# A change to a kernel

A Trainium2 kernel in raw Bass. Each change is traced through the code before it is run; then its result is given, and at the end why.

## The inputs

From the reference program:

~~~python
kernel_name = 'mk_decoder_preln_d1_seqx_r4_0ad0e3'
~~~

The reference program's inputs, by name, type and shape:

~~~text
x: float32 [8, 512, 256]
ctx_512: float32 [8, 512, 128]
L0_attn_W_qkv: float32 [768, 256]
L0_attn_b_qkv: float32 [768]
L0_attn_W_out: float32 [256, 256]
L0_attn_b_out: float32 [256]
L0_xattn_Wk: float32 [256, 256]
L0_xattn_bk: float32 [256]
L0_xattn_Wq: float32 [256, 256]
L0_xattn_bq: float32 [256]
L0_xattn_Wv: float32 [256, 256]
L0_xattn_bv: float32 [256]
L0_xattn_Wck: float32 [128, 256]
L0_xattn_bck: float32 [256]
L0_xattn_Wcq: float32 [256, 256]
L0_xattn_bcq: float32 [256]
L0_xattn_Wcv: float32 [128, 256]
L0_xattn_bcv: float32 [256]
L0_xattn_Wp: float32 [256, 256]
L0_xattn_bp: float32 [256]
L0_ffn_Wg: float32 [256, 16]
L0_ffn_w1: float32 [16, 256, 1024]
L0_ffn_w2: float32 [16, 1024, 256]
~~~

## The kernel

This version passes the check below. Parts that the changes do not touch are left out, as marked.

~~~python
from contextlib import ExitStack
import numpy as np
import concourse.bass as bass
from concourse import mybir
F32 = mybir.dt.float32
F16 = mybir.dt.float16
BF16 = mybir.dt.bfloat16
U32 = mybir.dt.uint32
ALU = mybir.AluOpType
ACT = mybir.ActivationFunctionType
AX_X = mybir.AxisListType.X
P = 128
NB, T, D, DC = 8, 512, 256, 128
H, HD = 16, 16
TT = T // P
FT = D // P
GH = 4
# ... lines 18 to 22 left out
E, CAP, F = 16, NB * T // 16, 1024
FF = F // P
PART = 64
STACK = 3 * HD
MROWS = STACK + 2
PAIRS = H // 2
S_BANKS = ((1, 2), (0, 1), (2, 0)) * 10 + ((1, 2), (1, 0))
WSCALE = 16.0
MSCALE = 1024.0
# ... lines 32 to 42 left out
class Body:
    def __init__(self, kind, prev, nxt, nx2, n, dn=0, route=False):
        self.kind, self.prev, self.nxt, self.nx2, self.route = kind, prev, nxt, nx2, route
# ... lines 46 to 49 left out
        self.ln_steps = (2, 4, 5, 6) if kind else (2, 3, 4, 5)
        self.route_steps = (11, 14, 16, 17) if kind else (12, 13, 14, 15)
        self.chain_slots = (22, 23, 24, 25, 26) if kind else (22, 23, 23, 25, 25)
        self.recip_slot, self.norm_slot = (7, 9) if kind else (5, 6)
        self.load_slots = ((2, 3, 6, 7, 8, 9, 10, 11) if nxt == "A" else (1, 2, 3, 6, 7, 8, 9, 10)) if kind else (2, 2, 3, 3, 4, 4, 5, 5)
# ... lines 55 to 61 stand in the diff
            else self.base[sem] + k
    def batch(self, ahead=0):
        n = self.n + ahead
        if n < NB:
            return n + self.dn * self.i if self.dn else n
        b = (n - NB) // 2
        return b + (self.dn // 2) * self.i if self.dn else b
    def counts(self):
# ... lines 70 to 86 left out
        ln = int(self.nx2 in ("A", "B"))
        rt = int(self.route)
        c["bn_done"] = c["ln_var"] = c["ln_rstd"] = c["ln_out"] = ln + rt
        c["ln_step"] = 3 * (ln + rt)
        c["x_bias"] = ln
        c["xT_out"] = c["xT_lo"] = 2 * ln
        c["ctx_in"] = 16 * int(self.nx2 == "C")
        c["ctxT_out"] = c["ctxT_lo"] = int(self.nx2 == "C")
        rope = 4 * int(self.nx2 == "A")
        for s in ("rope_in", "rope_cos", "rope_sin", "rope_out"):
            c[s] = rope
        c["swap_in_0"] = c["swap_in_1"] = 16 * rope
        c["hi_out"] = c["lo_out"] = 4 if self.nx2 else 0
        c["parts_stored"] = 128 if self.nx2 else 0
        c["stack_in"] = 16 * len(LOADS) if prep else 0
        c["v_out"] = 4 if prep else 0
        c["x_out"] = 2 if self.fin else 0
        c["zT_out"] = 2 * rt
        c["route_dve"] = ROUTE_STEPS * rt
# ... lines 106 to 110 left out
    def av(self, t):
        kind = self.kind if t >= 3 else self.prev
# ... lines 113 to 116 left out
        first = q_from(kind, unit % 8 // 2)
# ... lines 118 to 120 left out
        return sum(self.av(i) is not None for i in range(t + 1))
    def jobs(self):
        out = []
        if self.nxt:
            out += [(0 if self.kind else 2, "v", 0), (2 if self.kind else 4, "v", 1), (29, "negmax", 0)]
        if self.kind:
# ... lines 127 to 133 stand in the diff
            out += [(7, "ctxT", 0), (9, "proj", 0), (11, "proj", 1), (14, "proj", 2), (17, "proj", 3)]
        if self.fin:
            out += [(25 if self.nx2 == "A" else 24, "out", 0), (28, "out", 1)] if self.kind else [(8, "out", 0), (9, "out", 1)]
        if self.route:
            out += [(19, "zT", 0), (20, "zT", 1), (22, "logits", 0), (25, "count", 0)]
# ... lines 139 to 146 stand in the diff
            return "negmax_rows", (j if j else 4) if self.kind else 1
        return {"xT": ("xT_lo", j + 1), "ctxT": ("ctxT_lo", 1), "zT": ("zT_out", j + 1), "v": ("v_out", 2 * j + 2),
                "out": ("x_out", j + 1), "logits": ("route_dve", 2),
                "count": ("route_dve", 12)}[name]
# ... lines 151 to 153 left out
def plan():
    blocks = [
# ... lines 156 to 161 left out
        (1, [Body("B", "A", "C", "B", 8)]),
        (1, [Body("C", "B", "B", "C", 9)]),
        (1, [b for n in range(10, 22, 2) for b in (Body("B", "C", "C", "B", n), Body("C", "B", "B", "C", n + 1, route=True))]),
        (1, [Body("B", "C", "C", None, 22)]),
        (1, [Body("C", "B", None, None, 23, route=True)]),
# ... lines 167 to 172 stand in the diff
            for s, k in b.counts().items():
                b.base[s] = total.get(s, 0) + cycle.get(s, 0)
# ... lines 175 to 191 left out
def need(eng, sem, value):
    if not isinstance(value, int) or value > 0:
        eng.wait_ge(sem, value)
def build(nc, a):
    blocks, total = plan()
    ctx = ExitStack()
    with ctx:
        def sb(name, shape, dt):
            return ctx.enter_context(nc.sbuf_tensor(name, shape, dt))
        def sem(name):
            return ctx.enter_context(nc.semaphore(name))
# ... lines 203 to 206 left out
        psS = ctx.enter_context(nc.psum_tensor("psS", [P, RING_S, T], F32))
        psK = ctx.enter_context(nc.psum_tensor("psK", [P, RING_K, T], F32))
        psO = ctx.enter_context(nc.psum_tensor("psO", [P, T], F32))
        psM = ctx.enter_context(nc.psum_tensor("psM", [P, T], F32))
        X = sb("X", [P, NB, TT * D], F32)
        stack = sb("stack", [P, 2, 2, PAIRS * T], F16)
        spare = sb("spare", [P, 8192], F32)
        probs = sb("probs", [P, P_RING, 2, T], F32)
        V = sb("V", [P, 2, TT, H * 2 * HD], F32)
        parts = sb("parts", [P, 2, FT, 2, T], F16)
        xn = sb("xn", [P, TT, D], F32)
        xT = sb("xT", [P, 2, FT, T], F16)
        U = sb("U", [P, 2, T], F32)
# ... lines 220 to 229 left out
        shared = sb("shared", [P, 3072 + 1536], F32)
        rope_cs = shared[:, 0:1024].rearrange("p (s t) -> p s t", s=2)
# ... lines 232 to 237 stand in the diff
        ctxT = shared[:, 1536:2048].bitcast(F16).rearrange("p (a t) -> p a t", a=2)
        zT = shared[:, 2048:3072].rearrange("p (f t) -> p f t", f=FT)
# ... lines 240 to 265 left out
        raw_qkv = raw[:, 0:1536].rearrange("p (k n) -> p k n", k=FT)
# ... lines 267 to 274 left out
        zeros = spare[:, 0:2048]
        mconst = spare[0:2, 2048:2048 + PAIRS * T // 2].bitcast(F16)
# ... lines 277 to 287 left out
        psH = [psS[:, 0, :], psS[:, 1, :], psS[:, 2, :], psK[:, 0, :]]
        psY = [psK[:, 1, :], psK[:, 2, :]]
        psR = [psO[:, :], psM[:, :]]
# ... lines 291 to 298 stand in the diff
                                            for n in ("ew1_in", "ew2_in", "rows_in"))
        rowsT_done, rows_hi, rows_lo, hid_done, hid_hi, hid_lo, y_done, y_out, w1_hi, w1_lo, w2_hi, w2_lo = (
            sem(n) for n in ("rowsT_done", "rows_hi", "rows_lo", "hid_done", "hid_hi", "hid_lo", "y_done", "y_out",
                             "w1_hi", "w1_lo", "w2_hi", "w2_lo"))
        back_in, put_done = ([sem(f"{n}_{c}") for c in range(2)] for n in ("back_in", "put_done"))
# ... lines 304 to 312 left out
        def product(out, left, right, ks):
            steps = [(k, x, y) for k in ks for x, y in products]
            for k, x, y in steps:
                mm = nc.tensor.matmul(out, left(x, k), right(y, k), start=(k, x, y) == steps[0], stop=(k, x, y) == steps[-1])
            return mm
        def stack_of(parity, q_or_k):
            return stack[:, parity, q_or_k, :].rearrange("p (h t) -> p h t", h=PAIRS)
# ... lines 320 to 328 stand in the diff
            return t // 8 - 1 if b.kind and t > 2 and t % 8 == 2 else None
        def expert_hi(act, e, c, loaded, which):
# ... lines 331 to 338 left out
        block = ctx.enter_context(nc.Block())
        @block.sync
# ... lines 341 to 357 stand in the diff
                    sp.dma_start(raw_x[:, j, :, :], a[name].rearrange("(k p) n -> p k n", p=P)).then_inc(w_in, 16)
                sp.dma_start(raw_c[:, 0, :], a["L0_xattn_Wck"]).then_inc(w_in, 16)
                sp.dma_start(raw_c[:, 1, :], a["L0_xattn_Wcv"]).then_inc(w_in, 16)
                sp.dma_start(raw_p, a["L0_xattn_Wp"].rearrange("(k p) n -> p k n", p=P)).then_inc(w_in, 16)
                sp.dma_start(wg[:, :, :], a["L0_ffn_Wg"].rearrange("(k p) n -> p k n", p=P)).then_inc(w_in, 16)
            rows_flat, back_flat = (d.rearrange("(p r) d -> p (r d)", p=P) for d in (rows_dram, back_dram))
            def clear(k):
                dst = rows_flat if k < 16 else back_flat
                n = 512 if k < 32 else 64
                sp.dma_start(dst[:, 512 * (k % 16 if k < 32 else 16):][:, 0:n], zeros[:, 0:n]).then_inc(rows_zero, 16)
            for b in stretches(sp, blocks):
# ... lines 369 to 380 stand in the diff
                            for hh in range(2):
                                sp.dma_start(stack[PART * hh + STACK:PART * hh + MROWS, par, 1, :], mconst).then_inc(stack_set, 16)
                    if b.route and t == 14:
                        need(sp, s["x_out"], b.at("x_out", 2 if b.fin else 0))
                        gb = b.batch(-1) if b.kind is None else b.batch(-2)
                        sp.dma_start(a["out"][bass.ds(gb, 1)].rearrange("o (t p) d -> p (o t) d", p=P),
                                     X[:, bass.ds(gb, 1), :].rearrange("p o (t d) -> p (o t) d", t=TT)).then_inc(s["x_stored"], 16)
                    if t == 0 and b.nx2 == "C":
                        need(sp, s["ctxT_out"], b.at("ctxT_out"))
                        if b.n == 7:
                            sp.wait_ge(s["lo_out"], b.at("lo_out"))
                        sp.dma_start(ctx_sb, a["ctx"][bass.ds(b.batch(2), 1)].rearrange("o (t p) c -> p (o t) c", p=P)
                                     ).then_inc(s["ctx_in"], 16)
                    for slot, name, g in jobs:
                        if name == "negmax" and t == slot:
                            sp.wait_ge(s["negmax_rows"], b.at("negmax_rows", g if b.kind and g else (4 if b.kind else 1)))
                            for part in range(2):
                                sp.dma_start(stack_of(b.parity if g else np_, 0)[STACK + part::PART, 2 * g:2 * g + 2, :],
# ... lines 399 to 408 stand in the diff
                        mine = t > 2
                        k = (1 if b.prev else 0) + g + 1 if mine else 1
# ... lines 411 to 413 left out
                        for ft in range(FT):
                            sp.dma_start(packed[2 * HD * g:2 * HD * (g + 1), ft, :],
                                         U[PART * ft + HD:PART * ft + 3 * HD, g % 2, :]).then_inc(s[f"packed_{g % 2}"], 16)
                            sp.dma_start(sums[PART * ft + HD * g:PART * ft + HD * (g + 1), :],
                                         U[PART * ft:PART * (ft + 1):3 * HD, g % 2, :]).then_inc(s[f"packed_{g % 2}"], 16)
# ... lines 419 to 436 left out
                    for slot, name, j in jobs:
# ... lines 438 to 444 stand in the diff
                                             parts[:, qk, ft, half, :]).then_inc(s["parts_stored"], 16)
# ... lines 446 to 478 left out
        def _(pe):
# ... lines 480 to 482 left out
            def keep_last(b, name, j):
# ... lines 484 to 489 left out
                if (name, j) == ("zT", 0):
# ... lines 491 to 493 left out
            def spare_bank(b, t):
# ... lines 495 to 506 stand in the diff
                for t in range(SLOTS):
                    av = b.av(t)
                    if av:
                        prev, unit, q0, q1, first = av
# ... lines 511 to 518 left out
                        for i in range(GH):
                            mm = nc.tensor.matmul(psO[32 * i:32 * i + 32, q0:q1], v_of(par)[:, kt, 2 * g + i % 2 + PAIRS * (i // 2), :],
# ... lines 521 to 554 left out
                    def exponents():
# ... lines 556 to 565 left out
                        for hh in range(2):
                            rows = slice(PART * hh, PART * hh + MROWS)
                            mm = nc.tensor.matmul(psK[:, banks[hh], q0:T], stack_of(b.parity, 1)[rows, hp, kt * P:(kt + 1) * P],
# ... lines 569 to 572 left out
                        if b.kind == "B":
# ... lines 574 to 577 left out
                            for hh in range(2):
                                rows = slice(PART * hh, PART * (hh + 1))
                                mm = nc.tensor.matmul(psK[:, banks[hh], q0:q0 + P], unit_b[rows, :], mask_k[rows, :], start=False,
                                                      stop=True, skip_group_check=True)
                                mm.then_inc(s["scores_k"], 1)
# ... lines 583 to 586 left out
                    for idx, (slot, name, j) in enumerate(jobs):
                        if slot != t:
                            continue
# ... lines 590 to 596 stand in the diff
                            route = name == "zT"
                            ln_no = int(b.nx2 in ("A", "B")) + 1 if route else 1
                            pe.wait_ge(s["ln_out"], b.at("ln_out", ln_no))
                            for tt in range(TT):
                                mm = nc.tensor.transpose(bank[:, tt * P:(tt + 1) * P], xn[:, tt, j * P:(j + 1) * P], ident)
                        elif name == "ctxT":
                            pe.wait_ge(s["ctx_in"], b.at("ctx_in", 16))
                            for tt in range(TT):
                                mm = nc.tensor.transpose(psM[:, tt * P:(tt + 1) * P], ctx_sb[:, tt, :], ident)
                        elif name == "proj":
                            ft, qk = j // 2, j % 2
                            if j == 0 and b.nx2 != "C":
                                pe.wait_ge(s["xT_lo"], b.at("xT_lo", 2))
                                if b.n < 0:
                                    pe.wait_ge(w_lo, 1)
                            if b.nx2 == "C" and qk == 1:
                                pe.wait_ge(s["ctxT_lo"], b.at("ctxT_lo", 1))
                                mm = product(psM[:, :], lambda x, k: wc[:, 0, x, ft * P:(ft + 1) * P],
                                             lambda y, k: ctxT[:, y, :], range(1))
                            else:
                                def w(x, k):
# ... lines 618 to 624 stand in the diff
                                out = psM[:, i * D:(i + 1) * D]
                                if b.nxt == "C":
                                    mm = product(out, lambda x, k: ctxT[:, x, tt * P:(tt + 1) * P], lambda y, k: wc[:, 1, y, :],
                                                 range(1))
                                    continue
                                mm = product(out, lambda x, k: xT[:, x, k, tt * P:(tt + 1) * P],
                                             lambda y, k: wqkv[:, y, k, 2 * D:3 * D] if b.nxt == "A" else wx[:, 2, y, k, :],
                                             range(FT))
                        elif name == "negmax":
# ... lines 634 to 636 left out
                            mm = nc.tensor.transpose(psM[0:TT * GH, 0:P], negmax[:, g % 2, :], ident)
                        elif name == "out":
                            pe.wait_ge(s["attn_out"], b.at("attn_out", FT if b.n == 24 else 1))
                            w = wo1 if b.fin == "A" else wp
                            for i in range(2):
                                tt = 2 * j + i
                                mm = product(bank[:, i * D:(i + 1) * D], lambda x, k: attn[:, x, k, tt * P:(tt + 1) * P],
                                             lambda y, k: w[:, y, k, :], range(FT))
                        elif name == "logits":
                            pe.wait_ge(s["zT_out"], b.at("zT_out", 2))
                            pe.wait_ge(w_in, 16 * 9)
                            for tt in range(TT):
                                for k in range(FT):
                                    mm = nc.tensor.matmul(psM[:, tt * E:(tt + 1) * E], zT[:, k, tt * P:(tt + 1) * P],
# ... lines 651 to 676 left out
            def hidden(e, c):
                pe.wait_ge(w1_lo, e + 1)
                pe.wait_ge(rows_lo, e + 1)
                for f2 in range(FF // 2):
                    need(pe, hid_lo, e * 4 + f2 - 3)
                    for i in range(2):
                        f = 2 * f2 + i
                        mm = product(psH[f2][:, i * CAP:(i + 1) * CAP], lambda x, k: w1_parts[c][:, x, k, f * P:(f + 1) * P],
                                     lambda y, k: rowsT[c][:, y, k, :], range(FT))
                    mm.then_inc(hid_done, 1)
            def output(e, c, free):
# ... lines 688 to 690 left out
                for st in range(2):
                    mm = product(psY[c][:, st * D:(st + 1) * D], lambda x, f: hT[c][:, x, f, st * P:(st + 1) * P],
# ... lines 693 to 711 left out
            output(E - 2, 0, E - 3)
            output(E - 1, 1, E - 2)
# ... lines 714 to 725 stand in the diff
                if b.n == 0:
# ... lines 727 to 733 stand in the diff
                    if b.n == 24 and t == b.attn_slot:
                        for ft in range(FT):
                            act.wait_ge(s["attn_sum"], b.at("attn_sum", ft + 1))
                            nc.scalar.copy(attn[:, 0, ft, :], recipB[:, ft, :]).then_inc(s["attn_hi"], 1)
                    elif b.fin and t == b.attn_slot:
                        act.wait_ge(*((s["attn_mul"], b.at("attn_mul", 1)) if b.fin == "A" else
                                      (s["attn_sum"], b.at("attn_sum", 1))))
                        need(act, s["x_out"], b.at("x_out"))
                        nc.scalar.copy(attn[:, 0, :, :], recipB[:, :, :]).then_inc(s["attn_hi"], 1)
# ... lines 743 to 769 left out
                    for idx, (slot, name, j) in enumerate(jobs):
                        if slot == t and name in ("xT", "zT", "ctxT", "proj", "negmax"):
                            act.wait_ge(s["jobs_done"], b.at("jobs_done", idx + 1))
                            if name == "xT":
                                need(act, s["v_out"], b.at("v_out"))
                                nc.scalar.copy(xT[:, 0, j, :], psM[:, :]).then_inc(s["xT_out"], 1)
                            elif name == "zT":
                                nc.scalar.copy(zT[:, j, :], job_bank(b, name, j)).then_inc(s["zT_out"], 1)
                            elif name == "ctxT":
                                nc.scalar.copy(ctxT[:, 0, :], psM[:, :]).then_inc(s["ctxT_out"], 1)
                            elif name == "proj":
# ... lines 781 to 788 stand in the diff
                                        need(act, s["parts_stored"], b.at("parts_stored"))
                                    nc.scalar.activation(parts[:, qk, ft, 0, :], psM[:, :], ACT.Identity, bias=bias
                                                         ).then_inc(s["hi_out"], 1)
                            else:
# ... lines 793 to 795 left out
                                nc.scalar.mul(mrows[:, 0, :], psM[0:TT * GH, 0:P], 1.0 / MSCALE).then_inc(s["negmax_hi"], 1)
                        if name == "proj" and b.nx2 == "A" and t == slot + (5 if b.n < 0 else 7):
# ... lines 798 to 804 stand in the diff
            def rows_high(e, c):
                act.wait_ge(rowsT_done, e + 1)
                need(act, hid_done, e * 4 - 4)
                nc.scalar.copy(rowsT[c][:, 0, :, :], psR[c].rearrange("p (m s) -> p m s", m=FT)).then_inc(rows_hi, 1)
# ... lines 809 to 814 left out
            def step(e, c, loaded, ahead=True):
# ... lines 816 to 834 left out
        def _(dve):
# ... lines 836 to 847 left out
            def layernorm(b, batch, t, steps, k):
                if t in steps[0:2]:
                    for tt in (0, 1) if t == steps[0] else (2, 3):
                        o = nc.vector.bn_stats(stats[:, tt, :], X[:, bass.ds(batch, 1), tt * D:(tt + 1) * D].rearrange("p o d -> p (o d)"))
                if t == steps[1]:
                    o.then_inc(s["bn_done"], 1)
                    need(dve, s["bn_done"], b.at("bn_done", k))
                    mean_e, ss_e, mean_o, ss_o = (stats[:, :, c] for c in (1, 2, 4, 5))
                    nc.vector.tensor_tensor(lnt[:, 0, :], mean_e, mean_o, ALU.add)
                    nc.vector.tensor_tensor(lnt[:, 1, :], mean_e, mean_o, ALU.subtract)
                    nc.vector.tensor_tensor(lnt[:, 2, :], ss_e, ss_o, ALU.add).then_inc(s["ln_step"], 1)
                    dve.wait_ge(s["ln_step"], b.at("ln_step", 3 * k - 2))
                    nc.vector.tensor_tensor(lnt[:, 3, :], lnt[:, 1, :], lnt[:, 1, :], ALU.mult).then_inc(s["ln_step"], 1)
                    nc.vector.tensor_scalar(lnt[:, 5, :], lnt[:, 0, :], 0.5, None, ALU.mult)
                    dve.wait_ge(s["ln_step"], b.at("ln_step", 3 * k - 1))
                    nc.vector.scalar_tensor_tensor(out=lnt[:, 4, :], in0=lnt[:, 3, :], scalar=D / 4.0, in1=lnt[:, 2, :],
                                                   op0=ALU.mult, op1=ALU.add).then_inc(s["ln_step"], 1)
                    dve.wait_ge(s["ln_step"], b.at("ln_step", 3 * k))
                    nc.vector.tensor_scalar(lnt[:, 6, :], lnt[:, 4, :], 1.0 / D, LN_EPS, ALU.mult, ALU.add
                                            ).then_inc(s["ln_var"], 1)
                if t in steps[2:4]:
                    dve.wait_ge(s["ln_rstd"], b.at("ln_rstd", k))
                    need(dve, s["scattered"], b.at("scattered"))
                    need(dve, s["xT_out"], b.at("xT_out", 2 * (k - 1)))
                    for tt in (0, 1) if t == steps[2] else (2, 3):
                        o = nc.vector.tensor_scalar(xn[:, tt, :], X[:, bass.ds(batch, 1), tt * D:(tt + 1) * D].rearrange("p o d -> p (o d)"),
                                                    lnt[:, 5, tt:tt + 1], rstd[:, tt:tt + 1], ALU.subtract, ALU.mult)
                if t == steps[3]:
                    o.then_inc(s["ln_out"], 1)
            for b in stretches(dve, blocks):
# ... lines 878 to 880 left out
                for t in range(SLOTS):
# ... lines 882 to 903 left out
                    if b.n == 24 and t == 5:
# ... lines 905 to 911 left out
                        for ft in range(FT):
                            nc.vector.tensor_tensor(recipB[:, ft, :], attn_b[:, ft, :], recipB[:, ft, :], ALU.add
                                                    ).then_inc(s["attn_sum"], 1)
                        for ft in range(FT):
                            dve.wait_ge(s["attn_hi"], b.at("attn_hi", ft + 1))
                            nc.vector.tensor_tensor(attn[:, 1, ft, :], recipB[:, ft, :], attn[:, 0, ft, :], ALU.subtract
# ... lines 918 to 932 stand in the diff
                        lo, hi = slice(0, PART), slice(PART, P)
# ... lines 934 to 943 left out
                        nc.vector.memset(mask_q[hi, hi], NEG).then_inc(cst_set, 1)
# ... lines 945 to 961 stand in the diff
                            continue
                        done = b.at("jobs_done", idx + 1)
                        if name == "proj" and b.nx2 != "A":
                            ft, qk = j // 2, j % 2
                            dve.wait_ge(s["hi_out"], b.at("hi_out", j + 1))
                            nc.vector.scalar_tensor_tensor(
                                out=parts[:, qk, ft, 1, :], in0=psM[:, :],
                                scalar=bias_qk[:, 2 * "ABC".index(b.nx2) + qk, ft:ft + 1], in1=parts[:, qk, ft, 0, :],
                                op0=ALU.add, op1=ALU.subtract).then_inc(s["lo_out"], 1)
# ... lines 971 to 1071 left out
            def step(e, c, loaded, put):
# ... lines 1073 to 1081 left out
            with dve.Fori(0, E // 2 - 2) as i:
                step(i * 2 + 3, 1, i * 16 + 32, i * 32 + 32)
                step(i * 2 + 4, 0, i * 16 + 32, i * 32 + 32)
            relu_low(E - 1, 1)
            for c in range(2):
                result(E - 2 + c, c, 16 * (E // 2), 16 * (E - 2))
# ... lines 1088 to 1097 stand in the diff
            for b in stretches(pool, blocks):
# ... lines 1099 to 1106 stand in the diff
                        need(pool, s["ln_out"], b.at("ln_out", 1))
                        xs = X[:, bass.ds(b.batch(2), 1), :].rearrange("p o (t d) -> p (o t) d", t=TT)
                        bo = bias_o[:, 0 if b.nx2 == "A" else 1, None, :].to_broadcast([P, TT, D])
                        nc.gpsimd.tensor_tensor(xs, xs, bo, ALU.add).then_inc(s["x_bias"], 1)
                    if t == b.norm_slot and b.prev and b.kind:
# ... lines 1112 to 1114 left out
                        nc.gpsimd.tensor_tensor(attn_b if b.prev == "B" else recipB[:, :, :], packed[:, :, :],
                                                recipB[:, :, :], ALU.mult).then_inc(s["attn_mul"], 1)
                        if b.prev == "C":
                            pool.wait_ge(s["attn_mul"], b.at("attn_mul", 1))
                            nc.gpsimd.tensor_tensor(recipB[:, :, :], attn_b, recipB[:, :, :], ALU.add
                                                    ).then_inc(s["attn_sum"], 1)
                    if b.fin and b.kind and t == b.attn_slot + 1:
                        pool.wait_ge(s["attn_hi"], b.at("attn_hi", 1))
# ... lines 1123 to 1145 stand in the diff
                    if b.route and t == 15:
                        need(pool, s["back_scattered"], b.at("back_scattered"))
                        need(pool, s["x_out"], b.at("x_out", 2 if b.fin else 0))
                        gb = b.batch(-1) if b.kind is None else b.batch(-2)
                        nc.gpsimd.tensor_copy(back[:, :, 0:D], X[:, bass.ds(gb, 1), :].rearrange("p o (t d) -> p (o t) d", t=TT)
                                              ).then_inc(s["back_set"], 1)
                    if b.route and t == b.scatter_slots[0]:
                        pool.wait_ge(s["index_out"], b.at("index_out", 1))
                        nc.gpsimd.tensor_tensor(back[:, :, D], rs[:, 3, :], gate_scale[:, :], ALU.mult).then_inc(s["gate_set"], 1)
# ... lines 1155 to 1191 left out
    before = (i[:, None] < i[None, :]).astype(np.float32)
# ... lines 1193 to 1199 left out
    rope = np.stack([np.cos(freqs)[:, col].T, np.sin(freqs)[:, col].T * np.where(i % 2, 1, -1)[:, None]]).astype(np.float32)
# ... lines 1201 to 1207 left out
    consts, rope = _constants()
# ... lines 1209 to 1224 left out
~~~

## The check

Each version is built for the chip and then run in the instruction-level simulator with its race detector on. The run must end, and the outputs must be finite and agree with the reference within bounds. A version can fail by a data race, a semaphore race, a deadlock, NaN or inf, wrong values, a read of memory that it has not written, or a refusal by the build. The simulator fills memory that was never written with NaN and refuses most reads of bytes that still belong to an earlier tile. The race detector takes semaphore waits and drains, with what follows from them, as order. Queue order serves between TensorE's matmuls and transposes, except in the row-tile case below; on another engine it does not order a compute instruction's write after an earlier compute instruction's read, whatever the distance. It also counts as data races, when nothing orders them, two engines on one PSUM bank and 32-partition quadrant, reads included; two matmuls from different row tiles of one tiling mode into one bank and quadrant; and two Pool instructions in which different Q7 cores both read or both write the same 16 partitions, the cores being counted from each operand's start partition. A wait on an engine's compute instruction covers its earlier compute instructions. Most reads of SBUF or PSUM bytes last written under another tensor's name are refused, padding included.

## Change 1, to the kernel above

~~~diff
--- before.py
+++ after.py
@@ -55,7 +55,7 @@
         self.warm_job = WARM_JOB.get(kind, {})
         self.warm_end = WARM_END.get(kind if route else (kind or "") + (nx2 or ""), {})
         self.warm_rows = {16: 3} if kind == "B" else {0: 3}
-        self.n, self.dn = n, dn
+        self.n, self.dn, self.ahead = n, dn, None
         self.base, self.stride, self.i = {}, {}, 0
     def at(self, sem, k=0):
         return self.base[sem] + self.i * self.stride.get(sem, 0) + k if self.stride.get(sem, 0) \
@@ -127,7 +127,7 @@
             out += [(5, "negmax", 1), (13, "negmax", 2), (21, "negmax", 3)]
         if self.nx2 == "A":
             out += [(6 if self.n < 0 else 7, "xT", 0), (7 if self.n < 0 else 9, "xT", 1)]
-            out += [({-2: 9, -1: 17}[self.n] + 2 * j if self.n < 0 else 11 + 4 * j, "proj", j) for j in range(4)]
+            out += [(9 + 2 * j if self.n < 0 else 11 + 4 * j, "proj", j) for j in range(4)]
         if self.nx2 == "B":
             out += [(8, "xT", 0), (10, "xT", 1), (14, "proj", 0), (16, "proj", 1), (18, "proj", 2), (22, "proj", 3)]
         if self.nx2 == "C":
@@ -139,8 +139,10 @@
         return sorted(out, key=lambda j: j[0])
     def freed(self, idx):
         if idx < 0:
-            return ("rope_in" if self.n < 0 else "negmax_rows" if self.kind else "route_dve"), 0
+            return ("jobs_done" if self.n == -2 else "rope_in" if self.n < 0 else "negmax_rows" if self.kind else "route_dve"), 0
         _, name, j = self.jobs()[idx]
+        if name == "proj" and self.n < 0:
+            return "rope_in", 1
         if name == "proj":
             return ("rope_in" if self.nx2 == "A" else "lo_out"), j + 1
         if name == "negmax":
@@ -167,6 +169,8 @@
         (1, [Body(None, "C", None, None, 24, route=True)]),
     ]
     total = {}
+    for (_, (first,)), (_, (second,)) in (blocks[0:2],):
+        first.ahead = second
     for times, bodies in blocks:
         cycle = {}
         for b in bodies:
@@ -232,6 +236,8 @@
         rope_x = shared[:, 1024:2048].rearrange("p (s t) -> p s t", s=2)
         rope_s = shared[:, 2048:3072].rearrange("p (s t) -> p s t", s=2)
         rope_c = xn[:, :, :].rearrange("p (s k) d -> p s (k d)", s=2)
+        first_x = spare[:, 4096:6144].rearrange("p (s t) -> p s t", s=4)
+        first_s = spare[:, 6144:8192].rearrange("p (s t) -> p s t", s=4)
         wqkv = shared[:, 3072:4608].bitcast(F16).rearrange("p (a k n) -> p a k n", a=2, k=FT)
         attn_b = shared[:, 0:1024].rearrange("p (f t) -> p f t", f=FT)
         ctx_sb = shared[:, 1024:1536].rearrange("p (t c) -> p t c", t=TT)
@@ -291,8 +297,8 @@
         back_sb = [probs[:, c, :, :].rearrange("p h t -> p (h t)")[:, 0:2 * (D + 2)].rearrange("p (s d) -> p s d", s=2)
                    for c in range(2)]
         s = {name: sem(name) for name in total}
-        x0_in, x1_in, x_in, w_in, wqkv_in, bias_in, cst_in, w_hi, w_lo = (
-            sem(n) for n in ("x0_in", "x1_in", "x_in", "w_in", "wqkv_in", "bias_in", "cst_in", "w_hi", "w_lo"))
+        x0_in, x1_in, x_in, w_in, raw_in, wqkv_in, bias_in, cst_in, w_hi, w_lo = (
+            sem(n) for n in ("x0_in", "x1_in", "x_in", "w_in", "raw_in", "wqkv_in", "bias_in", "cst_in", "w_hi", "w_lo"))
         rows_zero, spare_set, stack_set, cst_set, v_ones, misc_set = (
             sem(n) for n in ("rows_zero", "spare_set", "stack_set", "cst_set", "v_ones", "misc_set"))
         ew1_in, ew2_in, rows_in = ([sem(f"{n}_{c}") for c in range(2)]
@@ -320,9 +326,15 @@
         def v_of(parity):
             return V[:, parity, :, :].rearrange("p k (h c) -> p k h c", h=H)
         def job_bank(b, name, j):
+            if b.n < 0 and name == "proj" and j:
+                return psK[:, j - 1, :]
             if b.n == 24 and name in ("out", "zT"):
                 return {("out", 0): psM[:, :], ("out", 1): psK[:, 0, :], ("zT", 0): psK[:, 1, :], ("zT", 1): psK[:, 2, :]}[name, j]
             return psM[:, :]
+        def rope_bufs(b, j):
+            if b.n < 0:
+                return first_x[:, j, :], first_s[:, j, :], U[:, j % 2, :]
+            return rope_x[:, j % 2, :], rope_s[:, j % 2, :], rope_c[:, j % 2, :]
         def evacuated(b, t):
             if t == 2 and b.prev:
                 return NG - 1
@@ -341,17 +353,16 @@
         def _(sp):
             sp.dma_start(X[:, 0, :].rearrange("p (t d) -> p t d", t=TT),
                          a["x"][0].rearrange("(t p) d -> p t d", p=P)).then_inc(x0_in, 16)
-            sp.dma_start(raw_qkv, a["W_qkv_T"].rearrange("(k p) n -> p k n", p=P)).then_inc(wqkv_in, 16)
+            sp.dma_start(raw_qkv, a["W_qkv_T"].rearrange("(k p) n -> p k n", p=P)).then_inc(raw_in, 16)
+            sp.dma_start(X[:, 1, :].rearrange("p (t d) -> p t d", t=TT),
+                         a["x"][1].rearrange("(t p) d -> p t d", p=P)).then_inc(x1_in, 16)
             for j, src in enumerate((a["L0_attn_b_out"], a["L0_xattn_bp"])):
                 sp.dma_start(bias_o[:, j, :], src.rearrange("(o n) -> o n", o=1).to_broadcast([P, D])).then_inc(bias_in, 16)
             for j, src in enumerate((a["L0_attn_b_qkv"][2 * D:3 * D], a["L0_xattn_bv"], a["L0_xattn_bcv"])):
                 sp.dma_start(bias_v[:, j, :], src.rearrange("(o n) -> o n", o=1).to_broadcast([P, D])).then_inc(bias_in, 16)
-            sp.dma_start(X[:, 1, :].rearrange("p (t d) -> p t d", t=TT),
-                         a["x"][1].rearrange("(t p) d -> p t d", p=P)).then_inc(x1_in, 16)
-            def load_rest():
-                for n in range(2, NB):
-                    sp.dma_start(X[:, n, :].rearrange("p (t d) -> p t d", t=TT),
-                                 a["x"][n].rearrange("(t p) d -> p t d", p=P)).then_inc(x_in, 16)
+            def load_x(n):
+                sp.dma_start(X[:, n, :].rearrange("p (t d) -> p t d", t=TT),
+                             a["x"][n].rearrange("(t p) d -> p t d", p=P)).then_inc(x_in, 16)
             def load_weights():
                 sp.dma_start(raw_o, a["W_out_T"].rearrange("(k p) n -> p k n", p=P)).then_inc(w_in, 16)
                 for j, name in enumerate(("L0_xattn_Wq", "L0_xattn_Wk", "L0_xattn_Wv", "L0_xattn_Wcq")):
@@ -369,12 +380,13 @@
                 np_ = 1 - b.parity
                 jobs = b.jobs()
                 for t in range(SLOTS):
-                    if b.n == -1 and t == 0:
+                    if b.n == -2 and t == 0:
                         load_weights()
                     if b.n == 0 and t == 0:
                         sp.wait_ge(w_lo, 5)
-                    if b.n == -1 and t == 3:
-                        load_rest()
+                    for n, at, slot in ((2, -1, 17), (3, -1, 18), (4, 0, 12), (5, 0, 23), (6, 1, 12), (7, 1, 23)):
+                        if (b.n, t) == (at, slot):
+                            load_x(n)
                     if b.n == -1 and t == 4:
                         sp.wait_ge(spare_set, 2)
                         for par in range(2):
@@ -399,10 +411,11 @@
                                              mrows[:, part, :]).then_inc(s[f"negmax_in_{g % 2}"], 16)
                     for slot, name, j in jobs:
                         if name == "proj" and b.nx2 == "A" and t == slot:
-                            need(sp, s["lo_out"], b.at("lo_out", j - 1))
+                            need(sp, s["lo_out"], b.at("lo_out", j - (3 if b.n < 0 else 1)))
                             sp.wait_ge(s["rope_in"], b.at("rope_in", j + 1))
+                            rx, rs_, _ = rope_bufs(b, j)
                             for o in range(2):
-                                sp.dma_start(rope_s[o::2, j % 2, :], rope_x[1 - o::2, j % 2, :]).then_inc(s[f"swap_in_{j % 2}"], 16)
+                                sp.dma_start(rs_[o::2, :], rx[1 - o::2, :]).then_inc(s[f"swap_in_{j % 2}"], 16)
                     ago = {2: 0, 16: 6, 24: 6, 30: 4}.get(t)
                     g = evacuated(b, t - ago) if ago is not None else None
                     if g is not None:
@@ -438,7 +451,7 @@
                         if name != "proj":
                             continue
                         ft, qk = j // 2, j % 2
-                        if t == (slot + 6 if b.n < 0 else (22, 25, 30, 31)[j] if b.nx2 == "A" else slot + 2):
+                        if t == (slot + 7 if b.n < 0 else (22, 25, 30, 31)[j] if b.nx2 == "A" else slot + 2):
                             sp.wait_ge(s["lo_out"], b.at("lo_out", j + 1))
                             for half in range(2):
                                 sp.dma_start(parts_dram[b.parity, qk, ft, 1 - half if qk else half].rearrange("d (h t) -> h d t", h=PAIRS),
@@ -495,12 +508,13 @@
                 need(pe, s["exp_done"], b.at("exp_done", 2 * t))
                 return psK[:, 3 - sum(S_BANKS[t]), :]
             pe.wait_ge(cst_in, 16)
-            pe.wait_ge(wqkv_in, 16 * 8)
             for b in stretches(pe, blocks):
                 np_ = 1 - b.parity
                 if b.n == -1:
                     pe.wait_ge(cst_set, 15)
+                    pe.wait_ge(s["rope_in"], b.at("rope_in"))
                 if b.n == 0:
+                    pe.wait_ge(s["rope_in"], b.at("rope_in"))
                     pe.wait_ge(v_ones, 2)
                     pe.wait_ge(w_lo, 5)
                 jobs = b.jobs()
@@ -590,7 +604,7 @@
                         if b.n == 24:
                             keep_last(b, name, j)
                         freed = b.freed(idx - 1)
-                        if b.n != 24 or (name, j) not in (("out", 1), ("zT", 1)):
+                        if not (b.n < 0 and name == "proj" and j) and (b.n != 24 or (name, j) not in (("out", 1), ("zT", 1))):
                             need(pe, s[freed[0]], b.at(*freed))
                         bank = job_bank(b, name, j)
                         if name == "xT" or name == "zT":
@@ -618,7 +632,7 @@
                                     if b.nx2 == "A":
                                         return wqkv[:, x, k, qk * D + ft * P:qk * D + (ft + 1) * P]
                                     return wx[:, 3 if b.nx2 == "C" else qk, x, k, ft * P:(ft + 1) * P]
-                                mm = product(psM[:, :], w, lambda y, k: xT[:, y, k, :], range(FT))
+                                mm = product(bank, w, lambda y, k: xT[:, y, k, :], range(FT))
                         elif name == "v":
                             for i in range(2):
                                 tt = 2 * j + i
@@ -714,12 +728,13 @@
         @block.scalar
         def _(act):
             act.dma_start(consts[:, :], a["consts"]).then_inc(cst_in, 16)
-            act.dma_start(rope_cs, a["rope"].rearrange("s p t -> p s t")).then_inc(wqkv_in, 16)
             for j, name in enumerate(("A_bq", "A_bk", "L0_xattn_bq", "L0_xattn_bk", "L0_xattn_bcq", "L0_xattn_bck")):
                 src = a["L0_attn_b_qkv"][D * j:D * (j + 1)] if j < 2 else a[name]
                 with nc.allow_non_contiguous_dma("a bias per feature, once"):
                     act.dma_start(bias_qk[:, j, :], src.rearrange("(f p) -> p f", p=P)).then_inc(wqkv_in, 16)
-            act.wait_ge(wqkv_in, 16 * 8)
+                if j == 1:
+                    act.dma_start(rope_cs, a["rope"].rearrange("s p t -> p s t")).then_inc(wqkv_in, 16)
+            act.wait_ge(raw_in, 16)
             nc.scalar.mul(to_split[0][0][0], to_split[0][0][1], WSCALE).then_inc(w_hi, 1)
             for b in stretches(act, blocks):
                 np_ = 1 - b.parity
@@ -727,7 +742,9 @@
                     act.wait_ge(w_lo, 5)
                 jobs = b.jobs()
                 for t in range(SLOTS):
-                    if b.n == -1 and t == 9:
+                    if b.n == -2 and t == 9:
+                        act.wait_ge(wqkv_in, 16 * 7)
+                    if b.n == -1 and t == 17:
                         act.wait_ge(w_in, 16 * 9)
                         for dst, src in to_split[1][0:4]:
                             nc.scalar.mul(dst, src, WSCALE).then_inc(w_hi, 1)
@@ -781,8 +798,8 @@
                                 ft, qk = j // 2, j % 2
                                 bias = bias_qk[:, 2 * "ABC".index(b.nx2) + qk, ft:ft + 1]
                                 if b.nx2 == "A":
-                                    need(act, s["rope_out"], b.at("rope_out", j - 1))
-                                    nc.scalar.activation(rope_x[:, j % 2, :], psM[:, :], ACT.Identity, bias=bias,
+                                    need(act, s["rope_out"], b.at("rope_out", j - (3 if b.n < 0 else 1)))
+                                    nc.scalar.activation(rope_bufs(b, j)[0], job_bank(b, name, j), ACT.Identity, bias=bias,
                                                          scale=1.0 / WSCALE).then_inc(s["rope_in"], 1)
                                 else:
                                     if j == 0:
@@ -798,7 +815,7 @@
                             act.wait_ge(s["rope_out"], b.at("rope_out", j + 1))
                             if j == 0:
                                 need(act, s["parts_stored"], b.at("parts_stored"))
-                            nc.scalar.copy(parts[:, j % 2, j // 2, 0, :], rope_s[:, j % 2, :]).then_inc(s["hi_out"], 1)
+                            nc.scalar.copy(parts[:, j % 2, j // 2, 0, :], rope_bufs(b, j)[1]).then_inc(s["hi_out"], 1)
                         if name == "logits" and slot == t:
                             act.wait_ge(s["route_dve"], b.at("route_dve", 2))
                             nc.scalar.activation(rt[:, 1, :], rt[:, 0, :], ACT.Exp).then_inc(s["route_exp"], 1)
@@ -918,15 +935,19 @@
                                                     ).then_inc(s["attn_out"], 1)
                         for which in range(2):
                             expert_lo(1, 1, which)
-                    if ln and t in b.ln_steps:
+                    if ln and t in b.ln_steps and b.n != -1:
                         if b.nx2 == "A" and t == b.ln_steps[0]:
                             if b.n < 0:
-                                dve.wait_ge(*((x0_in, 16) if b.n == -2 else (x1_in, 16)))
-                            elif b.n == 0:
-                                dve.wait_ge(x_in, 16 * (NB - 2))
+                                dve.wait_ge(x0_in, 16)
+                            else:
+                                dve.wait_ge(x_in, 16 * (b.n + 1))
                         layernorm(b, b.batch(2), t, b.ln_steps, 1)
                     if b.n == -2 and t == 7:
                         split_low(*to_split[0], 1)
+                    if b.n == -2 and t == 8:
+                        dve.wait_ge(x1_in, 16)
+                        for step in b.ahead.ln_steps:
+                            layernorm(b.ahead, b.ahead.batch(2), step, b.ahead.ln_steps, 1)
                         dve.wait_ge(cst_in, 16)
                         nc.vector.tensor_copy(ident_h[:, :], ident).then_inc(cst_set, 1)
                         nc.vector.tensor_copy(tri, consts[:, 3 * P:4 * P]).then_inc(cst_set, 1)
@@ -945,17 +966,31 @@
                         nc.vector.tensor_copy(mask_k[hi, hi], consts[hi, 2 * P + PART:3 * P]).then_inc(cst_set, 1)
                         nc.vector.memset(mask_k[:, lo], NEG).then_inc(cst_set, 1)
                         nc.vector.memset(ones_bf[:, :], 1.0).then_inc(cst_set, 1)
-                    if b.n == -1 and t == 9:
+                    if b.n == -1 and t == 17:
                         nc.vector.tensor_scalar(bias_qk[:, 2:6, :], bias_qk[:, 2:6, :], WSCALE, None, ALU.mult)
                         for o in range(4):
                             split_low(to_split[1][o], to_split[1][4 + o], o + 2)
                     if b.n == -1 and t == 0:
-                        dve.wait_ge(wqkv_in, 16 * 8)
+                        dve.wait_ge(wqkv_in, 16 * 7)
                         dve.wait_ge(bias_in, 16 * 5)
-                    if b.n == -2 and t == 25:
+                    if b.n == -2 and t == 9:
                         for c in (0, 3 * HD):
                             nc.vector.memset(V[:, :, :, :].rearrange("p a k (h c) -> p (a k h) c", h=PAIRS)[:, :, c:c + HD], 1.0
                                              ).then_inc(v_ones, 1)
+                    for slot, name, j in jobs:
+                        if name == "proj" and b.n == -2 and t == slot + 2:
+                            rx, rs_, rc = rope_bufs(b, j)
+                            if j == 0:
+                                dve.wait_ge(wqkv_in, 16 * 7)
+                            dve.wait_ge(s[f"swap_in_{j % 2}"], b.at(f"swap_in_{j % 2}", 32 * (j // 2 + 1)))
+                            nc.vector.tensor_tensor(rs_, rs_, rope_cs[:, 1, :], ALU.mult).then_inc(s["rope_sin"], 1)
+                            dve.wait_ge(s["rope_cos"], b.at("rope_cos", j + 1))
+                            dve.wait_ge(s["rope_sin"], b.at("rope_sin", j + 1))
+                            nc.vector.tensor_tensor(rs_, rs_, rc, ALU.add).then_inc(s["rope_out"], 1)
+                        if name == "proj" and b.n == -2 and t == slot + 5:
+                            dve.wait_ge(s["hi_out"], b.at("hi_out", j + 1))
+                            nc.vector.tensor_tensor(parts[:, j % 2, j // 2, 1, :], rope_bufs(b, j)[1], parts[:, j % 2, j // 2, 0, :],
+                                                    ALU.subtract).then_inc(s["lo_out"], 1)
                     for idx, (slot, name, j) in enumerate(jobs):
                         behind = int(b.kind is not None and name in ("proj", "xT", "ctxT", "v"))
                         if slot + behind != t:
@@ -1088,10 +1123,10 @@
         @block.gpsimd
         def _(pool):
             pool.wait_ge(misc_set, 2)
-            pool.wait_ge(wqkv_in, 16 * 8)
-            nc.gpsimd.memset(zeros, 0.0).then_inc(spare_set, 1)
-            pair = float(np.array([MSCALE, MSCALE], np.float16).view(np.float32)[0])
-            nc.gpsimd.memset(mconst.bitcast(F32), pair).then_inc(spare_set, 1)
+            def constants():
+                nc.gpsimd.memset(zeros, 0.0).then_inc(spare_set, 1)
+                pair = float(np.array([MSCALE, MSCALE], np.float16).view(np.float32)[0])
+                nc.gpsimd.memset(mconst.bitcast(F32), pair).then_inc(spare_set, 1)
             def rstd_of(b, k):
                 need(pool, s["ln_var"], b.at("ln_var", k))
                 nc.gpsimd.tensor_tensor(rstd[:, :], lnt[:, 6, :], minus_half[:, :], ALU.pow).then_inc(s["ln_rstd"], 1)
@@ -1099,8 +1134,13 @@
                 jobs = b.jobs()
                 ln = int(b.nx2 in ("A", "B"))
                 for t in range(SLOTS):
-                    if ln and t == b.ln_steps[1]:
+                    if ln and t == b.ln_steps[1] and b.n != -1:
                         rstd_of(b, 1)
+                    if b.n == -2 and t == b.ln_steps[1]:
+                        constants()
+                    if b.n == -2 and t == 8:
+                        rstd_of(b.ahead, 1)
+                        pool.wait_ge(wqkv_in, 16 * 7)
                     if ln and t == b.ln_steps[3] + 1:
                         if b.n == -2:
                             pool.wait_ge(bias_in, 16 * 5)
@@ -1123,23 +1163,31 @@
                         nc.gpsimd.tensor_tensor(attn[:, 1, :, :], recipB[:, :, :], attn[:, 0, :, :], ALU.subtract
                                                 ).then_inc(s["attn_out"], 1)
                     for slot, name, j in jobs:
-                        if name == "proj" and b.nx2 == "A":
+                        if name == "proj" and b.n == -2 and t == slot + 1:
+                            pool.wait_ge(s["rope_in"], b.at("rope_in", j + 1))
+                            need(pool, s["rope_out"], b.at("rope_out", j - 1))
+                            nc.gpsimd.tensor_tensor(rope_bufs(b, j)[2], rope_bufs(b, j)[0], rope_cs[:, 0, :], ALU.mult
+                                                    ).then_inc(s["rope_cos"], 1)
+                        if name == "proj" and b.nx2 == "A" and b.n > -2:
+                            rx, rs_, rc = rope_bufs(b, j)
+                            if j == 0 and t == slot + 1 and b.n == -1:
+                                pool.wait_ge(s["lo_out"], b.at("lo_out"))
                             if t == slot + 1:
                                 pool.wait_ge(s["rope_in"], b.at("rope_in", j + 1))
                                 if j > 1 or b.n < 0:
                                     need(pool, s["rope_out"], b.at("rope_out", j - 1))
-                                nc.gpsimd.tensor_tensor(rope_c[:, j % 2, :], rope_x[:, j % 2, :], rope_cs[:, 0, :], ALU.mult
+                                nc.gpsimd.tensor_tensor(rc, rx, rope_cs[:, 0, :], ALU.mult
                                                         ).then_inc(s["rope_cos"], 1)
                                 pool.wait_ge(s["rope_cos"], b.at("rope_cos", j + 1))
                                 pool.wait_ge(s[f"swap_in_{j % 2}"], b.at(f"swap_in_{j % 2}", 32 * (j // 2 + 1)))
-                                nc.gpsimd.tensor_tensor(rope_s[:, j % 2, :], rope_s[:, j % 2, :], rope_cs[:, 1, :], ALU.mult
+                                nc.gpsimd.tensor_tensor(rs_, rs_, rope_cs[:, 1, :], ALU.mult
                                                         ).then_inc(s["rope_sin"], 1)
                                 pool.wait_ge(s["rope_sin"], b.at("rope_sin", j + 1))
-                                nc.gpsimd.tensor_tensor(rope_s[:, j % 2, :], rope_s[:, j % 2, :], rope_c[:, j % 2, :], ALU.add
+                                nc.gpsimd.tensor_tensor(rs_, rs_, rc, ALU.add
                                                         ).then_inc(s["rope_out"], 1)
                             if t == slot + (5 if b.n < 0 else 7):
                                 pool.wait_ge(s["hi_out"], b.at("hi_out", j + 1))
-                                nc.gpsimd.tensor_tensor(parts[:, j % 2, j // 2, 1, :], rope_s[:, j % 2, :], parts[:, j % 2, j // 2, 0, :],
+                                nc.gpsimd.tensor_tensor(parts[:, j % 2, j // 2, 1, :], rs_, parts[:, j % 2, j // 2, 0, :],
                                                         ALU.subtract).then_inc(s["lo_out"], 1)
                     if b.route and t == b.route_steps[1]:
                         rstd_of(b, ln + 1)
~~~

### Trace

1. Hunks in order.
- `Body.__init__`: new field `ahead`.
- `jobs`: the projections of n=-1 move from slots 17.. to 9, 11, 13, 15, as in n=-2.
- `freed`: n=-2 starts from `jobs_done`; a projection of n<0 frees on `rope_in`, 1.
- `plan`: `first.ahead = second`.
- New views `first_x` (spare 4096:6144) and `first_s` (spare 6144:8192).
- New semaphore `raw_in`.
- `job_bank`: projections 1 to 3 of n<0 go to psK banks 0 to 2. `rope_bufs`: four x/s buffers for n<0, cosine term in `U`.
- SP: W_qkv counts on `raw_in`, x[1] loads earlier, x[2..7] load one at a time on `x_in`, weights load in n=-2.
- SP swap: the `lo_out` wait goes from j-1 to j-3 for n<0; parts are stored at slot+7.
- PE: start wait removed, `rope_in` waits at n=-1 and n=0, `freed` skipped for j>0, `bank` as the output.
- ACT: rope load moved, `raw_in` wait, 16*7 wait at t=9, splits at t=17, `rope_out` wait j-3.
- DVE: layernorm of n=-1 done in n=-2 at t=8, per-batch `x_in` waits, `v_ones` at t=9, rope sine/add/low part for n=-2.
- Pool: constants delayed, early rstd, cosine term for n=-2, renamed buffers.

2. Space and views. `mconst` covers spare 2048:4096 (PAIRS*T//2 = 2048), so `first_x` starts right after it, and `first_s` ends at 8192, the tensor's end. Each is four times 512 fp32. There is no overlap with zeros or mconst. Where `raw` lies is left out; no conclusion is drawn from it.

3. Unpacking in `plan`. `(blocks[0:2],)` yields one list of two `(times, [body])` pairs, legal if each holds one body. Those two lines are left out. The bases of both bodies are set before `build` calls `layernorm(b.ahead, ...)`.

4. `wqkv_in` total. Six biases plus rope are 7 DMAs, 112 counts. ACT, DVE and Pool all wait 16*7. PE loses its start wait, but its first weight read follows `pe.wait_ge(w_lo, 1)`, and the split follows ACT's `act.wait_ge(raw_in, 16)`. These counts agree.

5. PSUM banks. In n=-2, projection 0 writes psM after `freed` of xT 1; projections 1 to 3 write psK 0, 1, 2 once each. Is psK rewritten while ACT still reads? At n=-1 PE waits `b.at("rope_in")` = 4, and at n=0 it waits 8, so every evacuation is done. Negmax at slot 29 follows projection 3 and waits `rope_in` base+1, which is the evacuation of psM by projection 0. The printed accesses are ordered; the warm-up matmuls are left out.

6. Early layernorm. DVE in n=-2, t=8 calls it with k=1, so `need(dve, s["xT_out"], b.at("xT_out", 0))` on the ahead body waits for 2, meaning both transposes of batch 0 have left `xn`. Could `lnt[:, 5]` be overwritten while still read? DVE's xT low parts at t=6 and 7 follow PE jobs that waited `ln_out`, so the earlier xn instructions are complete. Pool supplies `rstd_of(b.ahead, 1)` at its own t=8, which needs only `ln_var`. No cycle appears.

7. Buffers `first_x` and `U`. ACT in n=-1, j=0 waits `rope_out` 4+0-3 = 1: the add of n=-2, j=0, which followed its cosine read and its swap. For j=3 the wait is 4. Pool's write of `U[:, 0, :]` for j=2 waits `rope_out` 2, after the add of j=0. The memory reuse is covered.

8. The swap semaphore. Do the swaps of j=0 and j=2 still come one after the other? Both increment `swap_in_0`, two DMAs of 16 each. Formerly SP waited `lo_out` ≥ 1 before j=2's swap, and that low part follows the use of swap 0. Now `b.at("lo_out", j - 3)` in n=-2 gives -1 for j=2, and `need` emits nothing for it.

9. Remaining order in front of j=2's swap: SP waits `rope_in` ≥ 3. ACT's third evacuation waits `jobs_done` of projection 2 and `rope_out` at -1, which is skipped. PE's projection 2 skips `freed`. ACT's first wait on `rope_out` comes at slot 9+5 = 14, behind its evacuation of j=2 at t=13. Nothing on this path waits for swap 0 or for DVE's use of it.

10. DVE for j=0 waits `swap_in_0` ≥ 32 at t=11. The counts that can arrive are 16+16 from j=0 and 16+16 from j=2, with j=2's DMAs unordered against that wait. SP issues them in order, but the Trainium skill's DMA page states that completion is not FIFO per issuing engine and that DMAs in flight together need separate semaphores. So 32 can be met by increments of j=2 while a swap of j=0 still runs. The same holds for j=1 and j=3 on `swap_in_1`. In n=-1, j=2 waits only `lo_out` 3, the low parts of n=-2, so the fault recurs.

11. The `x_in` waits. SP issues `load_x(2)` at n=-1, t=17 and `load_x(3)` at t=18. No SP wait stands between: swaps end at slot 15, and the store at 11+7 = 18 comes after the load within that trip. DVE at n=0 waits `x_in` ≥ 16 for batch 2, where load 3 alone can supply the 16. The old code waited for the whole 16*(NB-2). This is a second race of the same sort, and it exposes `X[:, 2, :]` to a read during its load.

12. Rest of the rope path in n=-2. DVE's sine waits the swap, its add waits `rope_cos` and `rope_sin` j+1, the high copy waits `rope_out`, and the low part waits `hi_out`. Every producer has a place ahead of its consumer, so no hang shows.

13. Weighing. Values would probably come out right in nominal timing, since swap 0 starts well before swap 2. The detector judges by order, though, and on every schedule swap 0 and swap 2 share one semaphore with a partial wait and no ordering. That is met first, in n=-2; the `x_in` race follows at n=0. The forecast is a semaphore race.

Verdict before the run: it fails with a semaphore race (chance of passing: 10 in 100).

### Result

The version failed with a semaphore race.

~~~text
SemaphoreRace: SP (I-76) increments semaphore 135:swap_in_0 from 32 to 48 and is not ordered after DVE (I-20567)'s wait for it >= 32, which can be met by SP (I-70) (incremented it to 16), SP (I-71) (incremented it to 32) and also by SP (I-71) (incremented it to 32) and this update: on hardware the wait may pass after either.
~~~

## Trying a fix

Steps 8 to 10 hold: I-70 and I-71 are swap 0, DVE I-20567 waits for their 32, and I-76 is swap 2's first DMA. SP must follow the previous sine through `rope_sin`. Step 11's `x_in` needs serial loads and a count taken from `b.batch(2)`.

~~~diff
--- before.py
+++ after.py
@@ -362,4 +362,5 @@
                 sp.dma_start(bias_v[:, j, :], src.rearrange("(o n) -> o n", o=1).to_broadcast([P, D])).then_inc(bias_in, 16)
             def load_x(n):
+                need(sp, x_in, 16 * (n - 2))
                 sp.dma_start(X[:, n, :].rearrange("p (t d) -> p t d", t=TT),
                              a["x"][n].rearrange("(t p) d -> p t d", p=P)).then_inc(x_in, 16)
@@ -413,4 +414,6 @@
                         if name == "proj" and b.nx2 == "A" and t == slot:
                             need(sp, s["lo_out"], b.at("lo_out", j - (3 if b.n < 0 else 1)))
+                            if b.n < 0:
+                                need(sp, s["rope_sin"], b.at("rope_sin", j - 1))
                             sp.wait_ge(s["rope_in"], b.at("rope_in", j + 1))
                             rx, rs_, _ = rope_bufs(b, j)
@@ -941,5 +944,5 @@
                                 dve.wait_ge(x0_in, 16)
                             else:
-                                dve.wait_ge(x_in, 16 * (b.n + 1))
+                                dve.wait_ge(x_in, 16 * (b.batch(2) - 1))
                         layernorm(b, b.batch(2), t, b.ln_steps, 1)
                     if b.n == -2 and t == 7:
~~~

Swap j now follows the sine of j-2, hence its wait on the shared semaphore; for n=-1, counts 3 and 4 reach back to the DVE's sines. Each `x_in` increment follows the earlier ones. Every awaited sine lies at an earlier slot, so no cycle appears. The batch count equals the old one where `dn` is 0. The remaining risk is a hidden race in buffers or warm-up matmuls whose lines are left out. Chance of passing: 73 in 100.

The patched version passed the check.

The run passed, so these waits close the reported race and no second fault showed; the patched version was not run on a chip. The `rope_sin` wait cures the swap fault and keeps adjacent swaps overlapping. Serial loads order `x_in` but give up overlap among `load_x` transfers. "must" and "needs" are too strong: separate semaphores would do. "The previous sine" is that of j-2, the last one on the same semaphore, and at the `x_in` wait `b.batch(2)` differs from `b.n + 2` only where a left-out body sets `dn`. No hunk was tested alone.

## Why change 1 failed

A wait for a partial count of DMA increments holds only if any increment it did not count is ordered after it, or after the increments it counted. The message applies this rule, and the Trainium skill's DMA page agrees: early engine completions of a later DMA can fill the count. Before the change, `b.at("lo_out", j - 1)` protected these lines. On a chip DVE could multiply stale `first_s` rows; not run.

The trace in hindsight. Steps 8 to 10 decided it.

Step 7 is false in one number: "Pool's write of `U[:, 0, :]` for j=2 waits `rope_out` 2". The code has `b.at("rope_out", j - 1)`, which is 1 in n=-2. That count is the add of j=0, so the reuse stays covered.

Step 11's second race is real by the same rule, though the message does not report it, and no run showed it alone. The patched version lacks it: `need(sp, x_in, 16 * (n - 2))` lets load 3 start only after load 2 has landed. Steps 3 and 5 leaned partly on left-out lines.

To carry over. When a change loosens the wait ahead of a DMA to let more transfers run at once, check every semaphore those transfers share: a partial-count wait needs every increment it does not count ordered after it or after the increments it counts, or a semaphore per transfer in flight.
